# A change to a kernel

A Trainium2 kernel in raw Bass. Each change is traced through the code before it is run; then its result is given, and at the end why.

## The inputs

From the reference program:

~~~python
kernel_name = 'mk_cond_resid_d4_seqx_r4_e2dbf8'
~~~

The reference program's inputs, by name, type and shape:

~~~text
x: float32 [64, 64, 512]
itok_B_1_198: int32 [64]
itok_Bx257_0_4111: int32 [64, 257]
itok_B_37_3939: int32 [64]
itok_B_0_15: int32 [64]
itok_B_0_6: int32 [64]
L0_cond_weights: float32 [200, 64, 64]
L1_cond_Wq: float32 [512, 512]
L1_cond_Wk: float32 [256, 512]
L1_cond_Wv: float32 [256, 512]
L1_cond_Wo: float32 [512, 512]
L1_cond_q_norm_scale: float32 [64]
L1_cond_k_norm_scale: float32 [64]
L1_cond_k_blocks: float32 [4112, 4, 16, 64]
L1_cond_v_blocks: float32 [4112, 4, 16, 64]
L2_cond_W: float32 [16, 512, 512]
L2_cond_b: float32 [16, 512]
L3_cond_W: float32 [512, 512]
L3_cond_A: float32 [8, 16, 512]
L3_cond_Bm: float32 [8, 512, 16]
L3_cond_scalings: float32 [8]
~~~

## The kernel

This version passes the check below. Parts that the changes do not touch are left out, as marked.

~~~python
from contextlib import ExitStack
import concourse.bass as bass
from concourse import mybir
F32 = mybir.dt.float32
I32 = mybir.dt.int32
F32R = mybir.dt.float32r
BF16 = mybir.dt.bfloat16
ALU = mybir.AluOpType
ACT = mybir.ActivationFunctionType
AXX = mybir.AxisListType.X
NB, T, D = 64, 64, 512
PAIRS = NB // 2
P = 128
KC = D // P
H, G, HD = 8, 4, 64
GP = G // 2
BLOCK, NBLK, NPOOL = 16, 257, 4112
# ... lines 18 to 22 left out
CH = SPAN // 3
NCH = 3
WSLOTS = 5
NW = NB * WSLOTS
# ... lines 27 to 34 left out
E, NA, RANK, S0 = 16, 8, 16, 200
# ... lines 36 to 38 left out
SPLACE = NB * SLOTS // 3
# ... lines 40 to 50 left out
def at(tile, per_tile, i):
    return tile * per_tile + (i + 1)
def wait(eng, sem, value):
    if isinstance(value, int) and value <= 0:
        return
    eng.wait_ge(sem, value)
def wait_all(eng, passed, *pairs):
    for sem, value in pairs:
        wait(eng, sem, value)
    eng.sem_inc(passed, 1)
def exact_products(mm, out, pairs, start, stop):
    todo = [(l, r) for lh, ll, rh, rl in pairs for l, r in ((lh, rh), (lh, rl), (ll, rh))]
    for i, (l, r) in enumerate(todo):
        last = mm(out, l, r, start=start and i == 0, stop=stop and i == len(todo) - 1)
    return last
def build(nc, t, out):
    ctx = ExitStack()
    with ctx:
        def sb(name, shape, dt=F32):
            return ctx.enter_context(nc.sbuf_tensor(name, shape, dt))
        def sem(name):
            return ctx.enter_context(nc.semaphore(name))
        bank = [ctx.enter_context(nc.psum_tensor(f"bank{i}", [P, 512], F32)) for i in range(8)]
        x1_d = nc.dram_tensor("x1_scratch", [PAIRS, P, D], F32).ap()
        qt_d = nc.dram_tensor("qt_scratch", [PAIRS, P, D], F32).ap()
# ... lines 76 to 82 stand in the diff
        w0_v = t["w0"].rearrange("(s c) d -> s c d", c=T)
        w2_v = t["w2"].rearrange("(e p) f -> e p f", p=P)
        b2_v = t["b2"].unsqueeze(1).to_broadcast([E, T, D])
        ident = sb("ident", [P, P])
        mask = sb("mask", [P, MASKW])
        pm = sb("pm", [P, 1], I32)
        pmf = sb("pmf", [P, 1])
        idxT = sb("idxT", [CH, 2 * NCH, NB], I32)
# ... lines 91 to 97 stand in the diff
        NWL = KC * D * 2
# ... lines 99 to 107 stand in the diff
        s_const = sem("const_ready")
        s_small = sem("small_in")
# ... lines 110 to 126 left out
        s_wqh = sem("wqkv_high")
        s_wq = sem("wqkv_split")
# ... lines 129 to 134 stand in the diff
        s_ri = sem("norm_ready")
        s_xin = sem("x_in")
# ... lines 137 to 160 left out
        with pa:
            def sa(name, shape, dt=F32):
                return pa.enter_context(nc.sbuf_tensor(name, shape, dt))
            wlr = sa("wlr", [P, NWR])
            a_raw = wlr[:, NWL:NWL + KC * P]
            b_raw = wlr[:, NWL + KC * P:NWR]
# ... lines 167 to 170 left out
            X = sa("X", [P, D])
            X1 = sa("X1", [P, D])
            XTH = sa("XTH", [P, KC, P], F32R)
            XTL = sa("XTL", [P, KC, P], F32R)
# ... lines 175 to 178 left out
            KVR = sa("KVR", [P, KVW])
# ... lines 180 to 193 left out
            trig = sa("trig", [P, 5, PAIRS, HD // 2])
# ... lines 195 to 207 left out
            f257 = sa("f257", [NB, NW])
# ... lines 209 to 220 left out
            row21 = sa("row21", [NB, 1], I32)
            row5 = sa("row5", [NB, 1], I32)
            tabi21 = sa("tabi21", [NB, SLOTS], I32)
            tabi5 = sa("tabi5", [NB, WSLOTS], I32)
# ... lines 225 to 228 left out
            mr = [shared[:, i * NB * SLOTS:(i + 1) * NB * SLOTS] for i in range(WSLOTS - 1)] + [mr_last[:, :]]
            tab21 = sa("tab21", [NB, SLOTS])
# ... lines 231 to 242 stand in the diff
            def bodies(eng, body, between={}):
                cuts = sorted({1, PAIRS - 3, PAIRS - 2, PAIRS - 1, PAIRS} | set(between))
# ... lines 245 to 257 left out
            def in_turn(*parts):
                def run():
                    for part in parts:
                        part()
                return run
# ... lines 263 to 267 left out
            def _(dve):
                n = [0]
                def step(ins, name=None):
                    n[0] += 1
                    ins.then_inc(s_prep, 1)
                    if name:
                        PREP[name] = n[0]
                    dve.wait_ge(s_prep, n[0])
# ... lines 276 to 283 left out
                def angles(a, b):
# ... lines 285 to 299 left out
                    for k in range(2):
                        last = v.tensor_scalar(y[:, k], y[:, k], -3.1415925, None, ALU.max)
# ... lines 302 to 313 left out
                def indices():
# ... lines 315 to 394 left out
                    step(v.tensor_scalar(none, lw, 0.0, BIG, ALU.is_equal, ALU.mult))
                    step(v.tensor_scalar(some, lw, 0.0, BIG, ALU.is_gt, ALU.mult))
                    yield
                    step(v.scalar_tensor_tensor(idxT[:, NCH:2 * NCH, :].rearrange("p c b -> p (c b)"), lw, -1.0, none,
                                                ALU.add, ALU.add))
                    v.tensor_tensor(idxT[:, 0:NCH, :].rearrange("p c b -> p (c b)"), old, some, ALU.add
                                    ).then_inc(s_idx, 1)
                    yield
                    step(v.tensor_scalar(pns[:, :], pni[:, :], 4, 1, ALU.arith_shift_right, ALU.bitwise_and))
# ... lines 404 to 412 stand in the diff
                    dve.wait_ge(s_l0, at(q, 1, 0))
                    wait(dve, s_x1o, 16 * q)
                    wait(dve, s_xtp, q)
                    v.tensor_tensor(X1[:, :], bank[0][:, :], X[:, :], ALU.add).then_inc(s_x1, 1)
# ... lines 417 to 422 left out
                def rotated(p, a, b, q, which):
                    dst, tab = ((RT, tab1), (SW, tab2))[which - 1]
                    v.tensor_tensor(dst[:, a:b, :], QK[:, a:b, :],
                                    tab[:, q, bass.ds(p, 1), :].to_broadcast([P, b - a, HD]),
                                    ALU.mult).then_inc(s_rope, 1)
                def variance(a, b):
                    v.tensor_scalar(var[:, a:b], ss[:, a:b], 1.0 / HD, EPS, ALU.mult, ALU.add).then_inc(s_var, 1)
                def keys_then_queries(p):
# ... lines 431 to 434 left out
                    for dst, tab in (RTL, tab1), (SWL, tab2):
                        v.tensor_tensor(dst, QK[:, H:H + G, :], tab[:, 1, p:p + 1, :].to_broadcast([P, G, HD]),
                                        ALU.mult).then_inc(s_rope, 1)
                    v.tensor_reduce(ss[:, H:H + G], SQ[:, H:H + G, :], AXX, ALU.add).then_inc(s_rope, 1)
                    dve.wait_ge(s_rope, done + 3)
                    variance(H, H + G)
                    v.tensor_tensor(RTL[:, :, 0:hh], RTL[:, :, 0:hh], SWL[:, :, hh:HD], ALU.add).then_inc(s_rope, 1)
                    v.tensor_tensor(RTL[:, :, hh:HD], RTL[:, :, hh:HD], SWL[:, :, 0:hh], ALU.add).then_inc(s_rope, 1)
# ... lines 443 to 446 left out
                    v.tensor_tensor(X[:, 0:G * HD].rearrange("p (g d) -> p g d", g=G), RTL,
                                    riL[:, :].unsqueeze(2).to_broadcast([P, G, HD]), ALU.mult).then_inc(s_krl, 1)
                    dve.wait_ge(s_qe, p + 1)
                    v.tensor_reduce(ss[:, 0:H], SQ[:, 0:H, :], AXX, ALU.add).then_inc(s_rope, 1)
# ... lines 451 to 468 left out
                def body(p):
# ... lines 470 to 486 left out
                    v.tensor_scalar(var[:, :], ss[:, :], 1.0 / HD, EPS, ALU.mult, ALU.add).then_inc(s_var, 1)
# ... lines 488 to 491 left out
                def split(high, low, raw):
                    return v.tensor_tensor(low, raw, high.bitcast(F32), ALU.subtract)
                def weight_low(k):
                    dve.wait_ge(s_wqh, k + 1)
                    split(wqh[:, k, :], wql[:, k, :], wqkv[:, k, :]).then_inc(s_wq, 1)
# ... lines 497 to 514 left out
                def go_on(n_steps, of=None):
                    def run():
                        for _ in range(n_steps):
                            next(of or work)
                    return run
                def more_tables(a, b):
                    def run():
                        dve.wait_ge(s_sin, 2)
                        tables(a, b)
# ... lines 524 to 530 stand in the diff
                def scale_b():
# ... lines 532 to 540 stand in the diff
                between.update({7: more_tables(EARLY, 12), 9: more_tables(12, 16), 12: more_tables(16, 20),
# ... lines 542 to 550 stand in the diff
            def _(sp):
                sp.dma_start(cond[:, :], t["cond"].rearrange("(o b) -> o b", o=1)).then_inc(s_cond, 16)
                sp.dma_start(X[:, :], x_v[0]).then_inc(s_xin, 16)
                def blocks(q):
                    numbers = [sp.value_load(cond[0:1, bass.ds(q * 2 + half, 1)], min_val=0, max_val=S0 - 1)
                               for half in range(2)]
                    wait(sp, s_l0, q)
                    for half, number in enumerate(numbers):
                        part = slice(half * T, (half + 1) * T)
                        sp.dma_start(bd[part, part], w0_v[bass.ds(number, 1)]).then_inc(s_bd, 16)
# ... lines 561 to 563 left out
                sp.dma_start(kvb[0:T, :], t["kv2"][0, :].partition_broadcast(T)).then_inc(s_posin, 16)
                sp.dma_start(kvb[T:P, :], t["kv2"][1, :].partition_broadcast(T)).then_inc(s_posin, 16)
# ... lines 566 to 584 left out
                def body(p):
                    if has_pair(p + 2):
                        blocks(p + 2)
                    if has_pair(p + 1):
                        sp.wait_ge(s_x1, at(p + 1, 1, 0))
                        sp.dma_start(x1_d[bass.ds(p + 1, 1)], X1[:, :]).then_inc(s_x1o, 16)
                    if has_pair(p + 2):
                        sp.dma_start(X[:, :], x_v[bass.ds(p + 2, 1)]).then_inc(s_xin, 16)
                    if has_pair(p - 2) and not is_last(p - 1):
                        store_qt(p - 2)
                    if has_pair(p - 1):
# ... lines 596 to 600 left out
                        rows = X if is_last(p - 1) else KVR
                        sp.dma_start(kvd_v[bass.ds(p - 1, 1)], rows[:, :]).then_inc(s_kvo, 16)
# ... lines 603 to 614 left out
                def late_weights(*loads):
                    def run():
                        sp.wait_ge(s_lw, 3)
# ... lines 618 to 631 stand in the diff
            def _(pool):
                made = [0]
# ... lines 634 to 639 left out
                counting(pm[0:T, :], 0, 0, 1)
                counting(pm[T:P, :], 0, 0, 1)
# ... lines 642 to 707 left out
                for c in range(NCH):
                    pool.wait_ge(s_old_e[0][c], 16)
                    pool.indirect_dma_start(
                        out=KVE[:, c * KVW:(c + 1) * KVW], out_offset=None, in_=kv_d,
                        in_offset=bass.IndirectOffsetOnAxis(ap=idxs_e[:, 0, NCH + c:NCH + c + 1], axis=0),
                        bounds_check=NB * T - 1, oob_is_err=False).then_inc(s_new_e[0], 16)
            @block.scalar
            def _(act):
                def copy(dst, src):
                    return nc.scalar.activation(dst, src, ACT.Copy)
                def turned(q):
                    act.wait_ge(s_xtp, at(q, 1, 0))
                    wait(act, s_kvps, q)
                    copy(XTH[:, :, :].rearrange("p a b -> p (a b)"), bank[1][:, :]).then_inc(s_xth, 1)
                for k in range(KC):
                    act.dma_start(wqkv[:, k, :], t["wqkv"][k * P:(k + 1) * P, :]).then_inc(s_wqkv[k], 16)
                for k in range(KC):
                    act.wait_ge(s_wqkv[k], 16)
                    copy(wqh[:, k, :], wqkv[:, k, :]).then_inc(s_wqh, 1)
# ... lines 727 to 731 left out
                def late_high(i):
                    def run():
                        act.wait_ge(s_wlate, 16 * 6)
                        part = slice(i * 1024, (i + 1) * 1024)
                        copy(wlh[:, part], wlr[:, part]).then_inc(s_wlh, 1)
# ... lines 737 to 744 stand in the diff
                    bk = bank[6][:, 0:G * HD].rearrange("p (g d) -> p g d", g=G)
                    act.wait_ge(s_kvps, p + 1)
                    act.wait_ge(s_rope, 5 * p)
                    copy(QK[:, H:H + G, :], bk)
                    nc.scalar.activation(SQ[:, H:H + G, :], bk, ACT.Square).then_inc(s_kve, 1)
                    act.wait_ge(s_x1, PAIRS)
                    copy(X[:, G * HD:KVW], bank[6][:, G * HD:KVW]).then_inc(s_ve, 1)
# ... lines 752 to 762 left out
                def body(p):
                    if is_last(p):
                        return keys_then_queries(p)
                    if has_pair(p):
                        act.wait_ge(s_qps, at(p, 1, 0))
                        wait(act, s_rope, 5 * p)
# ... lines 769 to 775 left out
                    if has_pair(p - 1):
                        wait(act, s_qto, 16 * (p - 1))
                        act.wait_ge(s_qtp, at(p - 1, 1, 0))
                        copy(QT[:, :, :, :].rearrange("p b c t -> p c b t"),
                             bank[4][:, :].rearrange("p (c b t) -> p c b t", c=KC, b=2)).then_inc(s_qt, 1)
                    if has_pair(p):
                        act.wait_ge(s_var, at(p, 1, 0))
                        nc.scalar.activation(sd[:, :], var[:, :], ACT.Sqrt).then_inc(s_sd, 1)
# ... lines 784 to 790 stand in the diff
                def counts():
                    pe.wait_ge(s_prep, PREP["later"])
                    for i2 in range(WSLOTS):
                        for i in range(WSLOTS):
                            last = mm(bank[5][0:NB, i2 * BLOCK:(i2 + 1) * BLOCK],
                                      later[:, i, :].rearrange("p (b s) -> p b s", s=WSLOTS)[:, :, i2],
                                      v80b[:, i * BLOCK:(i + 1) * BLOCK], start=(i == 0), stop=(i == WSLOTS - 1))
                    last.then_inc(s_cnt, 1)
                def writers():
                    pe.wait_ge(s_prep, PREP["uc"])
                    for n in range(3):
                        for i in range(WSLOTS):
                            last = mm(bank[5 + n][0:NB, 0:SPLACE], uc[:, i, :, :].rearrange("p h u -> p (h u)"),
                                      mr[i][:, n * SPLACE:(n + 1) * SPLACE],
                                      start=(i == 0), stop=(i == WSLOTS - 1))
                        last.then_inc(s_lw, 1)
                def placed():
# ... lines 808 to 814 left out
                    for c in range(NCH):
                        last = nc.tensor.transpose(bank[6][0:CH, c * NB:(c + 1) * NB], flat_[:, c * CH:(c + 1) * CH],
                                                   ident[0:NB, 0:NB])
                    last.then_inc(s_placed, 1)
                middle = {0: lambda: l0(1), 19: counts, 21: writers, 23: placed}
                def l0(q):
                    pe.wait_ge(s_xin, at(q, 16, 15))
                    pe.wait_ge(s_bd, at(q, 32, 31))
                    wait(pe, s_x1, q)
                    mm(bank[0][:, :], bd[:, :], X[:, :], start=True, stop=True).then_inc(s_l0, 1)
                def xt(q):
                    pe.wait_ge(s_x1, at(q, 1, 0))
                    wait(pe, s_xt, q)
                    for k in range(KC):
                        last = nc.tensor.transpose(bank[1][:, k * P:(k + 1) * P], X1[:, k * P:(k + 1) * P],
# ... lines 830 to 837 left out
                def body(p):
                    if has_pair(p):
# ... lines 840 to 843 left out
                        for k in range(KC):
                            if isinstance(p, int) and p == 0:
                                pe.wait_ge(s_wq, k + 1)
                            last = exact_products(mm, bank[2][:, :], [(XTH[:, k, :], XTL[:, k, :], wqh[:, k, 0:512],
# ... lines 848 to 857 left out
                    if has_pair(p - 1):
                        pe.wait_ge(s_qr, at(p - 1, 1, 0))
                        wait(pe, s_qt, p - 1)
                        for c in range(KC):
                            last = nc.tensor.transpose(bank[4][:, c * P:(c + 1) * P],
                                                       QR[:, 2 * c:2 * c + 2, :].rearrange("p a b -> p (a b)"),
                                                       ident[:, :])
                        last.then_inc(s_qtp, 1)
# ... lines 866 to 876 left out
        with pb:
            def sbt(name, shape, dt=F32):
                return pb.enter_context(nc.sbuf_tensor(name, shape, dt))
# ... lines 880 to 892 left out
            rs = sbt("rs", [P, 8])
            rinv = sbt("rinv", [P, 8])
            W2 = [[sbt(f"W2{i}{b}", [P, KC * D]) for b in range(2)] for i in range(2)]
            XB1 = sbt("XB1", [P, D])
            XB2 = sbt("XB2", [P, D])
            XB3 = sbt("XB3", [P, D])
            BB = sbt("BB", [P, D])
            XBB = sbt("XBB", [P, D])
            XO = sbt("XO", [P, D])
# ... lines 902 to 910 stand in the diff
            s_old = s_old_e + [[sem(f"kv_old{i}_{c}") for c in range(NCH)] for i in range(2, 4)]
            s_new = s_new_e + [sem(f"kv_new{i}") for i in range(2, 4)]
# ... lines 913 to 935 left out
            s_l2 = sem("l2_done")
            s_x3 = sem("x3_ready")
# ... lines 938 to 946 stand in the diff
            s_xal = sem("xa_split")
            s_l3 = sem("l3_done")
# ... lines 949 to 958 left out
            def last_dense(p):
                return isinstance(p, int) and p == PAIRS
# ... lines 961 to 963 left out
            def _(pool):
# ... lines 965 to 969 left out
                def body(pr, attention, dense, adapted):
# ... lines 971 to 983 left out
                    def fresh(b):
                        k = 2 * pr.par + b
                        for c in range(NCH):
                            wait_all(pool, s_pass_pool, (s_old[k][c], at(pr.i, 16, 15)))
                            pool.indirect_dma_start(
                                out=KV[k][:, c, :], out_offset=None, in_=kv_d,
                                in_offset=bass.IndirectOffsetOnAxis(ap=idxs[k][:, NCH + c:NCH + c + 1], axis=0),
                                bounds_check=NB * T - 1, oob_is_err=False).then_inc(s_new[k], 16)
# ... lines 992 to 1005 left out
            def _(sp):
                def queries(pr):
                    wait(sp, s_s, 8 * (pr.n - 1))
                    sp.dma_start(QB[pr.par][:, :, :, :].rearrange("p b c t -> p (b c t)"),
                                 qt_d[bass.ds(pr.n, 1)]).then_inc(s_qin[pr.par], 16)
                def store(q):
                    sp.wait_ge(s_xo, at(q, 1, 0))
                    sp.dma_start(out_v[bass.ds(q, 1)], XO[:, :]).then_inc(s_ost, 16)
                def windows(pr):
                    for b in range(2):
                        k, n = 2 * pr.par + b, pr.n * 2 + b
                        m0 = sp.value_load(moff[0:1, bass.ds(n, 1)], min_val=0, max_val=A_MAX)
                        wait(sp, s_mx, 8 * (pr.n - 2) + 4 * (b + 1))
# ... lines 1019 to 1026 stand in the diff
                        ahead = pr.move(1 + b)
                        if not (isinstance(p, int) and ahead.n >= PAIRS):
                            for c in range(NCH):
                                wait(sp, s_old[2 * ahead.par + 1 - b][c], at(ahead.i, 16, 15))
                    def weights(b):
                        e = sp.value_load(eid[0:1, bass.ds(p * 2 + b, 1)], min_val=0, max_val=E - 1)
                        wait(sp, s_l2, p - 1)
                        landed(b)
                        sp.dma_start(W2[pr.par][b][:, :], w2_v[bass.ds(e, 1)]).then_inc(s_w2in[pr.par][b], 16)
                    def bias_rows():
                        numbers = [sp.value_load(eid[0:1, bass.ds(p * 2 + b, 1)], min_val=0, max_val=E - 1)
                                   for b in range(2)]
# ... lines 1039 to 1058 stand in the diff
                        sp.wait_ge(s_qto, 16 * PAIRS)
                    if attention and not last_pair(pr):
                        queries(pr.move(1))
                        windows(pr.move(1))
                    if attention:
                        weights(0)
# ... lines 1065 to 1073 stand in the diff
                    sp.dma_start(XB1[:, :], x1_d[bass.ds(p, 1)]).then_inc(s_x1in, 16)
                    bias_rows()
# ... lines 1076 to 1079 left out
            def _(act):
                def copy(dst, src):
                    return nc.scalar.activation(dst, src, ACT.Copy)
                def keys(pr, b, gp):
                    act.wait_ge(s_ktp, at(pr.n, 4, 2 * b + gp))
                    copy(KT[b][:, gp, :], bank[4][:, 0:SPAN]).then_inc(s_kt, 1)
                def exp(p, u):
                    act.wait_ge(s_m, at(p, 8, u))
                    wait(act, s_ptp, p * 8 + u - 1)
                    nc.scalar.activation(PR[u % 2][:, :], SM[u % 2][:, :], ACT.Exp, bias=nb[:, u:u + 1],
                                         scale=SCALE, accum_out=rs[:, u:u + 1]).then_inc(s_e, 1)
                def probs(p, u):
                    act.wait_ge(s_ptp, at(p, 8, u))
                    wait(act, s_pv, p * 8 + u - 1)
                    copy(PT[u % 2][:, :, :].rearrange("p c t -> p (c t)"),
                         bank[2 + u % 2][0:CH, 0:NCH * P]).then_inc(s_pt, 1)
                def heads(p, b):
                    act.wait_ge(s_pv, at(p, 8, 4 * b + 3))
                    wait(act, s_o, p)
                    copy(OTH[:, :, b, :], bank[5][:, 0:256].rearrange("p (c t) -> p c t", c=KC)).then_inc(s_oth, 1)
                def body(pr, attention, dense, adapted):
# ... lines 1101 to 1107 stand in the diff
                    if attention:
                        keys(pr, 0, 1)
                        exp(p, 0)
                        exp(p, 1)
                    if dense:
# ... lines 1113 to 1119 left out
                    if dense:
                        act.wait_ge(s_x2p, at(q, 1, 0))
                        copy(XT2[:, :, :, :].rearrange("p k b t -> p (k b t)"), bank[7][:, :]).then_inc(s_xt2, 1)
# ... lines 1123 to 1138 left out
            def _(dve):
                v = nc.vector
                def low(dst, exact, high):
                    return v.tensor_tensor(dst, exact, high.bitcast(F32), ALU.subtract)
                def masked(pr, u):
# ... lines 1144 to 1149 left out
                    v.tensor_scalar(nb[:, u:u + 1], mx[:, u:u + 1], -SCALE, None, ALU.mult).then_inc(s_m, 1)
                def norm(p, j):
# ... lines 1152 to 1154 left out
                    for g2 in range(2):
                        v.tensor_scalar(PR[g2][:, :], PR[g2][:, :], rinv[:, 2 * j + g2:2 * j + g2 + 1], None,
                                        ALU.mult).then_inc(s_pn, 1)
                def heads(p, b):
                    dve.wait_ge(s_oth, at(p, 2, b))
                    low(OTL[:, :, b, :], bank[5][:, 0:256].rearrange("p (c t) -> p c t", c=KC),
                        OTH[:, :, b, :]).then_inc(s_ot, 1)
                def x3(q):
                    dve.wait_ge(s_l2, at(q, 1, 0))
                    v.tensor_tensor(XB3[:, :], bank[6][:, :], XBB[:, :], ALU.add).then_inc(s_x3, 1)
                def out_sum(r, of):
                    dve.wait_ge(s_l3, at(r, 1, 0))
# ... lines 1167 to 1196 stand in the diff
                    if adapted and not last_dense(p):
                        out_sum(r, 6)
                    if attention:
                        norm(p, 1)
                    if dense:
                        dve.wait_ge(s_o, at(q, 1, 0))
                        dve.wait_ge(s_x1in, at(q, 16, 15))
                        v.tensor_tensor(XB2[:, :], bank[7][:, :], XB1[:, :], ALU.add).then_inc(s_x2, 1)
# ... lines 1205 to 1209 left out
                    if dense:
                        dve.wait_ge(s_x2, at(q, 1, 0))
                        dve.wait_ge(s_bb, at(q, 32, 31))
                        wait(dve, s_x3, q)
                        v.tensor_tensor(XBB[:, :], XB2[:, :], BB[:, :], ALU.add).then_inc(s_xbb, 1)
# ... lines 1215 to 1227 left out
            def _(pe):
                mm = nc.tensor.matmul
                wo_h, wo_l, w3_h, w3_l = late(wlh, "wo"), late(wll, "wo"), late(wlh, "w3"), late(wll, "w3")
                def turn_x(tile, s_done):
                    for k in range(KC):
                        last = nc.tensor.transpose(bank[7][:, k * P:(k + 1) * P], tile[:, k * P:(k + 1) * P],
                                                   ident[:, :])
                    last.then_inc(s_done, 1)
                def keys(pr, b, gp):
# ... lines 1237 to 1240 left out
                    for c in range(NCH):
                        last = nc.tensor.transpose(bank[4][:, c * CH:(c + 1) * CH],
                                                   KV[k][:, c, gp * P:(gp + 1) * P], ident[0:CH, 0:CH])
                    last.then_inc(s_ktp, 1)
                def scores(pr, j):
# ... lines 1246 to 1250 left out
                    for g2 in range(2):
                        rows = slice(g2 * HD, (g2 + 1) * HD)
# ... lines 1253 to 1255 left out
                def turn(p, u):
                    pe.wait_ge(s_pn, at(p, 8, u))
                    wait(pe, s_pt, p * 8 + u - 1)
                    for c in range(NCH):
                        last = nc.tensor.transpose(bank[2 + u % 2][0:CH, c * P:(c + 1) * P],
                                                   PR[u % 2][:, c * CH:(c + 1) * CH], ident[:, :])
                    last.then_inc(s_ptp, 1)
                def values(pr, j):
                    p, b, gp = pr.n, j // 2, j % 2
                    pe.wait_ge(s_pt, at(p, 8, 2 * j + 1))
                    if gp == 0:
                        wait(pe, s_ot, 2 * p + b)
                    for c in range(NCH):
                        for g2 in range(2):
                            g = 2 * gp + g2
                            last = mm(bank[5][g2 * HD:(g2 + 1) * HD, gp * P:(gp + 1) * P],
                                      KV[2 * pr.par + b][:, c, (G + g) * HD:(G + g + 1) * HD], PT[g2][:, c, :],
                                      start=(c == 0), stop=(c == NCH - 1))
                            if c == NCH - 1:
                                last.then_inc(s_pv, 1)
                def output(q, a, b):
                    if a == 0:
                        pe.wait_ge(s_ot, at(q, 2, 1))
                    tok = [x[:, :, :, :].rearrange("p c b t -> p c (b t)") for x in (OTH, OTL)]
                    last = exact_products(mm, bank[7][:, :], [(tok[0][:, c, :], tok[1][:, c, :], wo_h[:, c, :],
                                                               wo_l[:, c, :]) for c in range(a, b)], a == 0, b == KC)
                    if b == KC:
                        last.then_inc(s_o, 1)
                def expert(pr, a, b):
                    if a == 0:
                        pe.wait_ge(s_xt2, at(pr.n, 1, 0))
                        wait(pe, s_xo, pr.n - 1)
                    for k in range(a, b):
                        for half in range(2):
                            if k == 0:
                                pe.wait_ge(s_w2in[pr.par][half], at(pr.i, 16, 15))
                            last = mm(bank[6][half * T:(half + 1) * T, :], XT2[:, k, half, :],
                                      W2[pr.par][half][:, k * D:(k + 1) * D], start=(k == 0), stop=(k == KC - 1),
                                      skip_group_check=True)
                    if b == KC:
# ... lines 1296 to 1312 stand in the diff
                        mm(bank[2][:, 0:P], ident[:, :], ident[:, :], start=True, stop=True)
                def last_output(before):
                    q, r = before.n, before.n - 1
                    pe.wait_ge(s_x3, at(r, 1, 0))
                    turn_x(XB3, s_x3p)
                    turn(q, 6)
# ... lines 1319 to 1324 stand in the diff
                    turn_x(XB2, s_x2p)
                    dense3(2, KC, False, 0)
# ... lines 1327 to 1329 left out
                def dense3(a, b, start, of=6):
                    exact_products(mm, bank[of][:, :], [(*x3t[k], w3_h[:, k, :], w3_l[:, k, :]) for k in range(a, b)],
                                   start, False)
                def dense3_high(r):
                    pe.wait_ge(s_xt3h, at(r, 1, 0))
# ... lines 1335 to 1341 stand in the diff
                    p, q, r = pr.n, pr.n - 1, pr.n - 2
                    before, more = pr.move(-1), attention and not last_pair(pr)
                    if last_dense(p):
# ... lines 1345 to 1347 left out
                    if adapted:
# ... lines 1349 to 1357 left out
                    if adapted:
                        dense3_high(r)
                        adapter(r, 7)
                    if dense:
                        values(before, 3)
                    if attention:
                        scores(pr, 1)
                        turn(p, 0)
# ... lines 1366 to 1377 stand in the diff
                        scores(pr, 2)
                    if dense:
# ... lines 1380 to 1385 left out
                    if dense:
# ... lines 1387 to 1401 left out
def kernel(**inputs):
# ... lines 1403 to 1411 left out
    def rows(pool):
# ... lines 1413 to 1445 left out
~~~

## The check

Each version is built for the chip and then run in the instruction-level simulator with its race detector on. The run must end, and the outputs must be finite and agree with the reference within bounds. A version can fail by a data race, a semaphore race, a deadlock, NaN or inf, wrong values, a read of memory that it has not written, or a refusal by the build. The simulator fills memory that was never written with NaN and refuses most reads of bytes that still belong to an earlier tile. The race detector takes semaphore waits and drains, with what follows from them, as order. Queue order serves between TensorE's matmuls and transposes, except in the row-tile case below; on another engine it does not order a compute instruction's write after an earlier compute instruction's read, whatever the distance. It also counts as data races, when nothing orders them, two engines on one PSUM bank and 32-partition quadrant, reads included; two matmuls from different row tiles of one tiling mode into one bank and quadrant; and two Pool instructions in which different Q7 cores both read or both write the same 16 partitions, the cores being counted from each operand's start partition. A wait on an engine's compute instruction covers its earlier compute instructions. Most reads of SBUF or PSUM bytes last written under another tensor's name are refused, padding included.

## Change 1, to the kernel above

~~~diff
--- before.py
+++ after.py
@@ -76,7 +76,7 @@
         kv_d = nc.dram_tensor("kv_scratch", [NB * T, KVW], F32).ap()
         tab_d = nc.dram_tensor("tab_scratch", [NB, SLOTS], F32).ap()
         tabw_d = nc.dram_tensor("tabw_scratch", [NB, WSLOTS], F32).ap()
-        bs_d = nc.dram_tensor("bs_scratch", [2, NA, RANK, D], F32).ap()
+        bs_d = nc.dram_tensor("bs_scratch", [NA, 4, RANK, D], F32).ap()
         x_v = t["x"].rearrange("(n p) f -> n p f", p=P)
         kvd_v = kv_d.rearrange("(n p) f -> n p f", p=P)
         out_v = out.rearrange("(n p) f -> n p f", p=P)
@@ -91,7 +91,7 @@
         moff = sb("moff", [1, NB], I32)
         eid = sb("eid", [1, NB], I32)
         aid = sb("aid", [1, NB], I32)
-        amask = sb("amask", [2 * 2 * RANK, P])
+        sel = sb("sel", [P, 2])
         KVE = sb("KVE", [CH, 2 * NCH * KVW])
         idxs_e = sb("idxs_e", [CH, 2, 2 * NCH], I32)
         QT = sb("QT", [P, 2, KC, T])
@@ -99,9 +99,7 @@
         NWR = NWL + KC * P + D
         wlh = sb("wlh", [P, NWL], F32R)
         wll = sb("wll", [P, NWL], F32R)
-        AS = sb("AS", [P, NA * KC, 2, RANK], F32R)
-        BSH = sb("BSH", [P, D], F32R)
-        BSL = sb("BSL", [P, D], F32R)
+        AS = sb("AS", [P, NA * KC, 4, RANK])
         def late(tile, which):
             a = {"wo": 0, "w3": KC * D}[which]
             return tile[:, a:a + KC * D].rearrange("p (k n) -> p k n", k=KC)
@@ -129,6 +127,7 @@
         s_wlh = sem("late_high")
         s_wl = sem("late_split")
         s_bsc = sem("b_scaled")
+        s_bso = sem("b_stored")
         s_xth = sem("x1t_high")
         s_sum = sem("rotation_summed")
         s_rsum = sem("rotation_half")
@@ -231,12 +230,14 @@
             tab5 = sa("tab5", [NB, WSLOTS])
             flat = trig[0:NB, :, :, :].rearrange("p a b c -> p (a b c)")
             phys = flat[:, 0:SPAN].rearrange("p (m u) -> p m u", u=BLOCK)
+            BSH, BSL = (trig[:, :, :, :].rearrange("p a b c -> p (a b c)")[:, i * D:(i + 1) * D].bitcast(F32R)
+                        for i in range(2))
             none, some = (trig[0:CH, 3 + i, :, :].rearrange("p b c -> p (b c)")[:, 0:NCH * NB] for i in range(2))
             ew, twb = wlr[0:NB, 0:NW], wlr[0:NB, NW:2 * NW]
             trb = wlr[0:NB, 2 * NW:2 * NW + NB * SLOTS].rearrange("p (b s) -> p b s", s=SLOTS)
-            pni = sa("pni", [NB, 1], I32)
-            pns = sa("pns", [NB, 1], I32)
-            pnf = sa("pnf", [NB, 1])
+            pni = sa("pni", [P, 1], I32)
+            pns = sa("pns", [P, 1], I32)
+            pnf = sa("pnf", [P, 1])
             scal = sa("scal", [P, 1])
             N_SMALL = 5
             block = pa.enter_context(nc.Block())
@@ -404,9 +405,9 @@
                     yield
                     step(v.tensor_copy(pnf[:, :], pns[:, :]))
                     yield
-                    step(v.tensor_scalar(amask[:, T:P], f257[:, 0:T], 0.0, pnf[:, 0:1], ALU.mult, ALU.add))
-                    yield
-                    step(v.tensor_scalar(amask[:, 0:T], amask[:, T:P], -1.0, 1.0, ALU.mult, ALU.add))
+                    step(v.tensor_copy(sel[:, 1:2], pnf[:, 0:1]))
+                    yield
+                    step(v.tensor_scalar(sel[:, 0:1], sel[:, 1:2], -2.0, 1.0, ALU.mult, ALU.add))
                     yield
                 def first(q):
                     dve.wait_ge(s_xin, at(q, 16, 15))
@@ -524,7 +525,7 @@
                     return run
                 def late_low(i):
                     def run():
-                        dve.wait_ge(s_wlh, i + 1)
+                        dve.wait_ge(s_wlh, i + 1 + i // 2)
                         part = slice(i * 1024, (i + 1) * 1024)
                         split(wlh[:, part], wll[:, part], wlr[:, part]).then_inc(s_wl, 1)
                     return run
@@ -532,9 +533,8 @@
                     dve.wait_ge(s_wlate, 16 * 6)
                     v.tensor_scalar(b_raw, b_raw, scal[:, 0:1], None, ALU.mult).then_inc(s_bsc, 1)
                 def adapter_low():
-                    dve.wait_ge(s_wlh, 5)
-                    split(AS[:, :, 0, :], AS[:, :, 1, :], a_raw.rearrange("p (e r) -> p e r", r=RANK))
-                    split(BSH[:, :], BSL[:, :], b_raw).then_inc(s_wl, 1)
+                    dve.wait_ge(s_wlh, 3)
+                    split(BSH, BSL, b_raw).then_inc(s_wl, 1)
                 between = {p: go_on(1, rest) for p in (0, 1, 2, 4)}
                 between.update({3: lambda: tables(EARLY // 2, EARLY), 5: go_on(2, rest),
                                 6: in_turn(go_on(1, rest), go_on(5))})
@@ -542,9 +542,8 @@
                                 13: more_tables(20, 24), 14: more_tables(24, 28), 22: more_tables(28, PAIRS)})
                 between.update({8: go_on(11), 10: go_on(8), 11: go_on(1)})
                 between.update({15: go_on(4), 16: go_on(4), 17: go_on(3), 18: go_on(2), 19: go_on(2), 20: go_on(2)})
-                between.update({21: go_on(1), 23: go_on(2), 26: go_on(4)})
-                between.update({27: late_low(0), 28: in_turn(scale_b, late_low(1)), 29: late_low(2),
-                                31: in_turn(late_low(3), adapter_low)})
+                between.update({21: go_on(1), 23: go_on(2), 26: in_turn(go_on(4), scale_b)})
+                between.update({27: late_low(0), 28: late_low(1), 29: adapter_low, 30: late_low(2), 31: late_low(3)})
                 bodies(dve, body, between)
                 assert next(work, "end") == "end"
             @block.sync
@@ -618,14 +617,20 @@
                         for dst, src in loads:
                             sp.dma_start(dst, src).then_inc(s_wlate, 16)
                     return run
+                def store_b():
+                    sp.wait_ge(s_wl, 3)
+                    for g in range(4):
+                        sp.dma_start(bs_d[:, g], (BSH, BSL)[g // 2].bitcast(F32)).then_inc(s_bso, 16)
                 sp.wait_ge(s_const, N_CONST)
                 bodies(sp, body, {
+                    30: store_b,
                     12: tables_out,
                     13: tables_in,
                     23: late_weights((late(wlr, "wo"), t["woT"].rearrange("(k p) n -> p k n", p=P))),
                     24: late_weights((late(wlr, "w3"), t["w3T"].rearrange("(k p) n -> p k n", p=P))),
                     25: late_weights((a_raw, t["aT"]), (b_raw, t["bT"]))})
                 store_qt(PAIRS - 1)
+                sp.wait_ge(s_bso, 64)
                 sp.wait_ge(s_x1o, 16 * PAIRS)
                 sp.wait_ge(s_kvo, 16 * PAIRS)
             @block.gpsimd
@@ -737,8 +742,9 @@
                     return run
                 def adapter_high():
                     act.wait_ge(s_bsc, 1)
-                    copy(AS[:, :, 0, :], a_raw.rearrange("p (e r) -> p e r", r=RANK))
-                    copy(BSH[:, :], b_raw).then_inc(s_wlh, 1)
+                    copy(AS[:, :, :, :], a_raw.rearrange("p (e r) -> p e r", r=RANK).unsqueeze(2).to_broadcast(
+                        [P, NA * KC, 4, RANK]))
+                    copy(BSH, b_raw).then_inc(s_wlh, 1)
                 bq = bank[2][:, :].rearrange("p (h d) -> p h d", h=H)
                 bk = bank[3][:, 0:G * HD].rearrange("p (g d) -> p g d", g=G)
                 def keys_then_queries(p):
@@ -784,7 +790,7 @@
                         wait(act, s_kvo, 16 * p)
                         copy(KVR[:, G * HD:KVW], bank[3][:, G * HD:KVW]).then_inc(s_ve, 1)
                 bodies(act, body, {6: lambda: sines(2, EARLY, PAIRS)} |
-                       {26: in_turn(late_high(0), late_high(1)), 27: late_high(2), 28: late_high(3), 29: adapter_high})
+                       {26: in_turn(late_high(0), late_high(1)), 27: adapter_high, 28: late_high(2), 29: late_high(3)})
             @block.tensor
             def _(pe):
                 mm = nc.tensor.matmul
@@ -902,9 +908,11 @@
             XT2 = sbt("XT2", [P, KC, 2, T])
             XTH3 = sbt("XTH3", [P, KC, P], F32R)
             XTL3 = sbt("XTL3", [P, KC, P], F32R)
-            AG = sbt("AG", [P, KC * 2, 2, RANK], F32R)
+            AG = sbt("AG", [P, 2, KC * T])
             BG = sbt("BG", [P, D], F32R)
-            XAM = sbt("XAM", [2 * 2 * RANK, P])
+            XT3 = sbt("XT3", [P, KC, P])
+            XAH = sbt("XAH", [P, T], F32R)
+            XAM = sbt("XAM", [P, T])
             XA = sbt("XA", [P, P], F32R)
             s_reg = s_reg_e + [sem(f"gather_args{i}") for i in range(2, 4)]
             s_fm = [sem(f"window_mask_in{i}") for i in range(4)]
@@ -938,9 +946,9 @@
             s_x3p = sem("x3_turned")
             s_xt3h = sem("x3t_high")
             s_xt3 = sem("x3t_ready")
-            s_bso = sem("b_stored")
             s_ag = sem("a_gathered")
             s_bg = sem("b_gathered")
+            s_xt3f = sem("x3t_whole")
             s_xa = sem("xa_done")
             s_xam = sem("xa_masked")
             s_xah = sem("xa_high")
@@ -1019,8 +1027,6 @@
                         sp.dma_start(FM[k][:, :], mask[:, bass.ds(m0, SPAN)]).then_inc(s_fm[k], 16)
                 queries(Pair(0, 0))
                 windows(Pair(0, 0))
-                for h, tile in enumerate((BSH, BSL)):
-                    sp.dma_start(bs_d[h].rearrange("e r n -> (e r) n"), tile[:, :].bitcast(F32)).then_inc(s_bso, 16)
                 def body(pr, attention, dense, adapted):
                     p = pr.n
                     def landed(b):
@@ -1039,20 +1045,17 @@
                         wait(sp, s_xbb, p)
                         for b, e in enumerate(numbers):
                             sp.dma_start(BB[b * T:(b + 1) * T, :], b2_v[bass.ds(e, 1)]).then_inc(s_bb, 16)
-                    def adapters(q):
+                    def adapter_columns(q):
                         numbers = [sp.value_load(aid[0:1, bass.ds(q * 2 + b, 1)], min_val=0, max_val=NA - 1)
                                    for b in range(2)]
                         wait(sp, s_xa, q)
                         for b, e in enumerate(numbers):
-                            sp.dma_start(AG[:, :, b, :].bitcast(F32),
-                                         AS[:, :, :, :].rearrange("p (e k) h r -> p e (k h) r", e=NA)[:, bass.ds(e, 1)]
-                                         .bitcast(F32)).then_inc(s_ag, 16)
+                            sp.dma_start(AG[:, b, :], AS[:, :, :, :].rearrange("p (e k) s r -> p e (k s r)", e=NA)
+                                         [:, bass.ds(e, 1)].rearrange("p o c -> p (o c)")).then_inc(s_ag, 16)
                         wait(sp, s_l3, q)
-                        for s in range(4):
-                            for b, e in enumerate(numbers):
-                                row = 32 * s + RANK * b
-                                sp.dma_start(BG[row:row + RANK, :].bitcast(F32), bs_d[s // 3, bass.ds(e, 1)]
-                                             ).then_inc(s_bg, 16)
+                        for b, e in enumerate(numbers):
+                            sp.dma_start(BG[b * T:(b + 1) * T, :].bitcast(F32), bs_d[bass.ds(e, 1)]
+                                         .rearrange("o g r n -> (o g r) n")).then_inc(s_bg, 16)
                     if isinstance(p, int) and p == 0:
                         sp.wait_ge(s_new[1], 16 * NCH)
                     if isinstance(p, int) and p == 0:
@@ -1065,9 +1068,7 @@
                     if adapted:
                         store(p - 2)
                     if dense:
-                        if isinstance(p, int) and p == 1:
-                            sp.wait_ge(s_bso, 32)
-                        adapters(p - 1)
+                        adapter_columns(p - 1)
                     if not attention:
                         return
                     wait(sp, s_x2, p)
@@ -1101,7 +1102,7 @@
                     p, q, r = pr.n, pr.n - 1, pr.n - 2
                     if adapted:
                         act.wait_ge(s_x3p, at(r, 1, 0))
-                        copy(XTH3[:, :, :].rearrange("p k t -> p (k t)"), bank[7][:, :]).then_inc(s_xt3h, 1)
+                        copy(XT3[:, :, :].rearrange("p k t -> p (k t)"), bank[7][:, :]).then_inc(s_xt3f, 1)
                     if dense:
                         probs(q, 6)
                         probs(q, 7)
@@ -1167,30 +1168,35 @@
                     dve.wait_ge(s_x3, at(r, 1, 0))
                     wait(dve, s_ost, 16 * r)
                     v.tensor_tensor(XO[:, :], bank[of][:, :], XB3[:, :], ALU.add).then_inc(s_xo, 1)
+                for b in range(2):
+                    v.memset(XA[b * T:(b + 1) * T, (1 - b) * T:(2 - b) * T].bitcast(F32), 0.0)
                 def body(pr, attention, dense, adapted):
                     p, q, r = pr.n, pr.n - 1, pr.n - 2
                     if attention:
                         masked(pr, 0)
                         masked(pr, 1)
                     if adapted:
+                        dve.wait_ge(s_xt3f, at(r, 1, 0))
+                        wait(dve, s_l3, r)
+                        v.tensor_copy(XTH3[:, :, :], XT3[:, :, :]).then_inc(s_xt3h, 1)
                         dve.wait_ge(s_xt3h, at(r, 1, 0))
-                        low(XTL3[:, :, :].rearrange("p k t -> p (k t)"), bank[7][:, :],
-                            XTH3[:, :, :].rearrange("p k t -> p (k t)")).then_inc(s_xt3, 1)
+                        low(XTL3[:, :, :], XT3[:, :, :], XTH3[:, :, :]).then_inc(s_xt3, 1)
                     if attention:
                         norm(p, 0)
                     if dense:
                         heads(q, 1)
                     if adapted:
                         dve.wait_ge(s_xa, at(r, 1, 0))
-                        two = 2 * RANK
+                        xa = bank[1 if last_dense(p) else 7][:, 0:T]
+                        v.tensor_copy(XAH[:, :], xa).then_inc(s_xah, 1)
+                        v.tensor_scalar(XAM[:, :], xa, sel[:, 1:2], None, ALU.mult).then_inc(s_xam, 1)
+                        dve.wait_ge(s_xah, at(r, 1, 0))
+                        dve.wait_ge(s_xam, at(r, 1, 0))
                         wait(dve, s_l3, r)
-                        v.tensor_tensor(XAM[:, :], bank[1 if last_dense(p) else 7][0:2 * two, 0:P], amask[:, :],
-                                        ALU.mult).then_inc(s_xam, 1)
-                        dve.wait_ge(s_xam, at(r, 1, 0))
-                        v.tensor_copy(XA[0:2 * two, :], XAM[:, :]).then_inc(s_xah, 1)
-                        v.tensor_copy(XA[3 * two:4 * two, :], XAM[0:two, :])
-                        dve.wait_ge(s_xah, at(r, 1, 0))
-                        low(XA[2 * two:3 * two, :], XAM[0:two, :], XA[0:two, :]).then_inc(s_xal, 1)
+                        for b in range(2):
+                            rows = slice(b * T, (b + 1) * T)
+                            v.scalar_tensor_tensor(XA[rows, rows], XAH[rows, :].bitcast(F32), sel[rows, 0:1],
+                                                   XAM[rows, :], ALU.mult, ALU.add).then_inc(s_xal, 1)
                     if attention:
                         masked(pr, 2)
                         masked(pr, 3)
@@ -1296,17 +1302,17 @@
                         last.then_inc(s_l2, 1)
                 x3t = [(XTH3[:, k, :], XTL3[:, k, :]) for k in range(KC)]
                 def adapter(r, of):
-                    pe.wait_ge(s_xt3, at(r, 1, 0))
+                    pe.wait_ge(s_xt3f, at(r, 1, 0))
                     pe.wait_ge(s_ag, at(r, 32, 31))
                     for k in range(KC):
-                        high_low = AG[:, 2 * k:2 * k + 2, :, :].rearrange("p h b r -> p (h b r)")
-                        for i, part in enumerate(x3t[k]):
-                            last = mm(bank[of][0:4 * RANK, 0:P], high_low, part, start=k == 0 and i == 0,
-                                      stop=k == KC - 1 and i == 1)
+                        for b in range(2):
+                            rows = slice(b * T, (b + 1) * T)
+                            last = mm(bank[of][rows, 0:T], AG[:, b, k * T:(k + 1) * T], XT3[:, k, rows],
+                                      start=k == 0, stop=k == KC - 1, skip_group_check=True)
                     last.then_inc(s_xa, 1)
                 def adapted_sum(r, of):
-                    pe.wait_ge(s_xal, at(r, 1, 0))
-                    pe.wait_ge(s_bg, at(r, 128, 127))
+                    pe.wait_ge(s_xal, at(r, 2, 1))
+                    pe.wait_ge(s_bg, at(r, 32, 31))
                     mm(bank[of][:, :], XA[:, :], BG[:, :], start=False, stop=True).then_inc(s_l3, 1)
                 def busy(n):
                     for _ in range(n):
@@ -1319,6 +1325,7 @@
                     turn(q, 7)
                     values(before, 3)
                     adapter(r, 1)
+                    pe.wait_ge(s_xt3, at(r, 1, 0))
                     output(q, 0, KC)
                     dense3(0, 2, True, 0)
                     pe.wait_ge(s_x2, at(q, 1, 0))
@@ -1335,7 +1342,8 @@
                     for k in range(KC):
                         for w in (w3_h, w3_l):
                             mm(bank[6][:, :], XTH3[:, k, :], w[:, k, :], start=k == 0 and w is w3_h, stop=False)
-                def dense3_low():
+                def dense3_low(r):
+                    pe.wait_ge(s_xt3, at(r, 1, 0))
                     for k in range(KC):
                         mm(bank[6][:, :], XTL3[:, k, :], w3_h[:, k, :], start=False, stop=False)
                 def body(pr, attention, dense, adapted):
@@ -1366,12 +1374,16 @@
                         turn(p, 1)
                         keys(pr, 1, 0)
                     if adapted:
-                        dense3_low()
+                        dense3_low(r)
+                    if dense:
+                        if adapted:
+                            pe.wait_ge(s_xah, at(r, 1, 0))
+                            pe.wait_ge(s_xam, at(r, 1, 0))
+                        output(q, 0, 2)
+                    if adapted:
                         adapted_sum(r, 6)
                     if dense:
-                        if adapted:
-                            pe.wait_ge(s_xam, at(r, 1, 0))
-                        output(q, 0, KC)
+                        output(q, 2, KC)
                     if attention:
                         values(pr, 0)
                     if attention:
~~~

### Trace

1. Hunks in order.
 - `bs_d` becomes `[NA, 4, RANK, D]`.
 - `amask` goes and `sel` `[P, 2]` comes.
 - `AS` becomes F32 `[P, 32, 4, 16]`. `BSH`/`BSL` leave the common space and become F32R views of `trig` columns 0:512 and 512:1024.
 - `s_bso` moves into phase A.
 - `pni`, `pns`, `pnf` grow to 128 rows, and `sel` is computed from them.
 - The `late_low` thresholds and the DVE, ACT and SP hooks are rescheduled. `store_b` is new.
 - Phase B: `AG` is F32 `[P, 2, 256]`; `XT3`, `XAH`, `s_xt3f` are new; `XAM` is `[P, 64]`.
 - The SP adapter loads, the ACT copy, the DVE splits, the PE adapter, `adapted_sum`, `dense3_low(r)` and the split `output` change.

2. Space. In the common part `AS` grows 4 KiB and `BSH`, `BSL` return 4 KiB; `amask` returns 512 bytes. Phase B gains 1 KiB (`AG`), 2 KiB (`XT3`) and 256 bytes (`XAH`), and loses 256 bytes (`XAM`). The growth is small and the total cannot be formed.

3. `s_wlh` order on ACT: hook 26 gives 1 and 2, `adapter_high` at 27 gives 3, `late_high(2)` gives 4, `late_high(3)` gives 5. `i + 1 + i // 2` yields 1, 2, 4, 5 for i = 0..3, and `adapter_low` waits for 3. On DVE, `s_wl` reaches 1, 2, then 3 at `adapter_low`; `store_b` waits for 3. All counts match.

4. Does the new schedule deadlock? DVE hook 26 waits for `s_wlate` 96, which ACT hook 26 already waits for. ACT hook 27 needs `s_bsc` from DVE 26. DVE 29 needs ACT 27, and SP 30 needs DVE 29. In the printed body, SP trip p loads X for p+2 and stores kv for p-1, so DVE trip 29 needs nothing from SP trip 30. No cycle appears.

5. Can `BSH` in `trig` clobber live data? `trig` columns 0:1024 are `trig[:, 0]`, which also hold `phys`. The last tables run at DVE hook 22. PE's `placed` transposes end before `s_placed`, and their result feeds the `idxT` steps. The remaining `go_on(4)` precedes `scale_b` in one `in_turn`. ACT writes `BSH` after `act.wait_ge(s_bsc, 1)`, and a wait on DVE's instruction covers its earlier ones, including what they waited for. `none` and `some` lie in planes 3 and 4. Whether another view such as `RTL` lies on plane 0 stands in left-out lines.

6. `store_b` reads `BSH` and `BSL` `[128, 512]` into `bs_d[:, g]`, `[8, 16, 512]`: 65536 elements on each side, row order (e r) in both. The SBUF side keeps partitions in dim 0, as the Trainium skill's DMA page requires. The two shapes differ by more than a size-1 dim; the Trainium skill does not say that a builder refuses this. Four DMAs give 64, and `sp.wait_ge(s_bso, 64)` stands before SP leaves the block. That replaces the removed wait for 32 and also covers reuse of `trig` by phase B tensors.

7. `sel`: row p holds bit 4 of p in column 1 and 1-2*bit in column 0. The old `amask` took the same bit on rows 0..63. The rows 64..127 of `pni` must come from its writer, which is left out; a writer addressing `pni[:, :]` fills them. Both old steps become two new steps with two yields, so the `go_on` counts hold.

8. Numerics. `AG[:, b, k*T:(k+1)*T]` holds (s r), 64 columns, so bank rows b*64 + 16s + r hold xa of batch b four times over. Where bit = 0, `XA` = `XAH`; where bit = 1, `XA` = xa - `XAH`, the low part. The copies are high, low, high, low. `BG` rows by g are `BSH`, `BSH`, `BSL`, `BSL`. The products high·high, low·high, high·low and low·low sum correctly. The off-diagonal blocks of `XA` are cleared by `memset` before the loop, under its own name, and s_xal orders that before PE.

9. Adapter matmuls into one bank: b = 0 writes partitions 0-63 and b = 1 writes 64-127. The Trainium skill's PSUM page says a first matmul clears bits only in the quadrants it writes, so interleaving the two groups over k is safe. Bank 7 hazards: ACT's read of the turned x ends with `s_xt3f`, which `adapter` waits for. DVE's two reads end with `s_xah` and `s_xam`, both waited for before `output(q, 0, 2)`. In `last_output` the xa bank is 1, and bank 7 was read only by ACT.

10. `XT3` reuse at r = 1: ACT waits for `s_x3p` 2. PE turned `XB3` after `s_x3` 2 and after its own adapter(0). DVE produced x3(1) after its `low` of r = 0. Both earlier readers are covered.

11. `XTH3` and `XTL3` reuse: DVE waits `s_l3` for r; the sum follows every read of the split parts by PE. `dense3_low(r)` and `last_output` each wait for `s_xt3`, which replaces the wait lost in `adapter`.

12. `XAH` and `XAM` reuse inside DVE, a write after an earlier read: queue order does not serve. The wait `s_l3` ≥ r precedes the write, and PE raised that only after `s_xal` ≥ 2r, the completions of both reading instructions. This closes through PE. Read after write has its own `s_xah` and `s_xam` waits.

13. Loads: two `s_ag` DMAs per pair give 32(r+1), which `at(r, 32, 31)` asks for; `s_bg` likewise drops from 128 to 32. `AG` reuse waits for `s_xa`, and `BG` reuse for `s_l3`. For q = 0 both waits vanish correctly; for q = 31 they ask for 31.

14. PE order: dense3_high, adapter, values, scores, turns, dense3_low, output 0:2, adapted_sum, output 2:4. Bank 6 and bank 7 groups interleave, but in different banks. DVE reaches `s_xal` without anything from the later half of output. DVE's `wait(dve, s_l3, r)` asks only for the previous trip's sum; at r = 31 that is pair 30's sum. No cycle is seen.

15. Operands: `scalar_tensor_tensor` reads `XAH`, `XAM` and `sel` at the same start partition, 0 or 64. The PSUM-reading instructions each take one PSUM tensor.

16. Weighing: the riskiest new access is `BSH` over `trig`, closed for printed users by `s_bsc` and `s_bso`. Leftover doubt lies in the hidden writer of `pni`, hidden aliases, and the shape pair in `store_b`. No printed line fails, so the forecast is a pass.

Verdict before the run: it passes the check (chance of passing: 71 in 100).

### Result

The version passed the check. It also gave the right result on a Trainium2 chip.

## Why change 1 passed

A near version failed with a data race:

~~~text
PsumBankConflict: PSUM bank conflict (core 0): DVE READ(bank7) and the earlier Activation READ(bank7) both use PSUM bank 7, partitions 0-31, and nothing orders them: the earlier instruction is Activation instruction #318 and engine DVE is only synchronized with Activation instructions through #317.
Prior Instruction I-4447 : ACT Activation out=[dt.float32@XT3_set:[[512, 128], [1, 512]]] in=[dt.float32@bank7_set:[[512, 128], [1, 512]], 0, 1, 0] func=ActivationFunctionType.Copy  update:S[x3t_whole]++1
[cut]
~~~

From that version to this one (the hunks that bear on the fault; one other is left out):

~~~diff
--- before.py
+++ after.py
@@ -1103,5 +1103,4 @@
                     if adapted:
                         act.wait_ge(s_x3p, at(r, 1, 0))
-                        copy(XTH3[:, :, :].rearrange("p k t -> p (k t)"), bank[7][:, :]).then_inc(s_xt3h, 1)
                         copy(XT3[:, :, :].rearrange("p k t -> p (k t)"), bank[7][:, :]).then_inc(s_xt3f, 1)
                     if dense:
@@ -1178,7 +1177,9 @@
                         masked(pr, 1)
                     if adapted:
+                        dve.wait_ge(s_xt3f, at(r, 1, 0))
+                        wait(dve, s_l3, r)
+                        v.tensor_copy(XTH3[:, :, :], XT3[:, :, :]).then_inc(s_xt3h, 1)
                         dve.wait_ge(s_xt3h, at(r, 1, 0))
-                        low(XTL3[:, :, :].rearrange("p k t -> p (k t)"), bank[7][:, :],
-                            XTH3[:, :, :].rearrange("p k t -> p (k t)")).then_inc(s_xt3, 1)
+                        low(XTL3[:, :, :], XT3[:, :, :], XTH3[:, :, :]).then_inc(s_xt3, 1)
                     if attention:
                         norm(p, 0)
@@ -1325,4 +1326,5 @@
                     values(before, 3)
                     adapter(r, 1)
+                    pe.wait_ge(s_xt3, at(r, 1, 0))
                     output(q, 0, KC)
                     dense3(0, 2, True, 0)
@@ -1341,5 +1343,6 @@
                         for w in (w3_h, w3_l):
                             mm(bank[6][:, :], XTH3[:, k, :], w[:, k, :], start=k == 0 and w is w3_h, stop=False)
-                def dense3_low():
+                def dense3_low(r):
+                    pe.wait_ge(s_xt3, at(r, 1, 0))
                     for k in range(KC):
                         mm(bank[6][:, :], XTL3[:, k, :], w3_h[:, k, :], start=False, stop=False)
@@ -1372,5 +1375,5 @@
                         keys(pr, 1, 0)
                     if adapted:
-                        dense3_low()
+                        dense3_low(r)
                     if dense:
                         if adapted:
~~~

The place most easily broken is bank 7 after `turn_x(XB3, s_x3p)`. Activation and Vector both want the turned x, and the check counts two engines on one bank and quadrant as a race, reads included. The PSUM page of the Trainium skill says ACT and DVE reads collide on trn2 as well.

In the near version ACT read bank 7 twice, into `XTH3` with `s_xt3h` and then into `XT3` with `s_xt3f`. DVE waited only for `s_xt3h` and then read bank 7 in `low`. The message names the `XT3` copy as instruction #318, with DVE synchronized through #317, likely the `XTH3` copy. The DVE instruction is cut off; likely it is that `low`.

Here ACT reads bank 7 once. DVE runs `dve.wait_ge(s_xt3f, at(r, 1, 0))` and makes both parts from `XT3` in SBUF. DVE's later read of xa in bank 7 follows `s_xa`, which PE raises after its own `s_xt3f` wait.

Since DVE now writes `XTH3`, `wait(dve, s_l3, r)` stands before that write and orders PE's earlier reads. The same wait covers the rewrites of `XAH` and `XAM`. `pe.wait_ge(s_xt3, at(r, 1, 0))` in `dense3_low(r)` and `last_output` guards `XTL3`. The near version's diff shows no such wait; what it would have done there is not run.

The trace in hindsight. Steps 9, 11 and 12 decided it: ACT's bank 7 read ends before PE overwrites the bank, the split parts wait for `s_l3` and `s_xt3`, and `XAH`/`XAM` are rewritten behind `s_l3`. The trace never named the closest hazard, DVE splitting x while ACT still reads bank 7.

Step 5 (aliases of `trig` such as `RTL`) and step 7 (the writer of `pni`) rested on left-out lines. The pass settles both for this version, along with the shape pair in `store_b` and the space sum that step 2 could not form.

To carry over. When a second copy out of one PSUM bank is added on one engine, check that another engine reading that bank waits for the last of the copies, not the first; reading the SBUF copy instead removes the bank conflict, provided its completion is waited for.
